# A change to a kernel

A Trainium2 kernel in Tile for eight cores. Each change is traced through the code before it is run; then its result is given, and at the end why.

## The inputs

From the reference program:

~~~python
kernel_name = 'mk_seq_preln_d2_jaxref_r8_a04901'
~~~

The reference program's inputs, by name, type and shape, before any split over the cores:

~~~text
L0_attn_x: bfloat16 [4, 512, 256]
L0_attn_W_q: bfloat16 [256, 256]
L0_attn_W_k: bfloat16 [256, 256]
L0_attn_W_v: bfloat16 [256, 256]
L0_attn_W_o: bfloat16 [256, 256]
L0_ffn_Wr: bfloat16 [256, 12]
L0_ffn_br: bfloat16 [12]
L0_ffn_w1: bfloat16 [12, 256, 640]
L0_ffn_b1: bfloat16 [12, 640]
L0_ffn_w2: bfloat16 [12, 640, 256]
L0_ffn_b2: bfloat16 [12, 256]
L0_ffn_Wp1: bfloat16 [256, 128]
L0_ffn_bp1: bfloat16 [128]
L0_ffn_Wp2: bfloat16 [128, 1]
L0_ffn_bp2: bfloat16 [1]
L1_attn_kv_k: bfloat16 [32, 128, 256]
L1_attn_kv_v: bfloat16 [32, 128, 256]
L1_attn_Wq: bfloat16 [256, 256]
L1_attn_Wo: bfloat16 [256, 256]
L1_ffn_gate_w: bfloat16 [8, 256]
L1_ffn_w_gate: bfloat16 [8, 256, 176]
L1_ffn_w_up: bfloat16 [8, 256, 176]
L1_ffn_w_down: bfloat16 [8, 176, 256]
L1_ffn_shgate_w: bfloat16 [256]
L1_ffn_shw_gate: bfloat16 [256, 352]
L1_ffn_shw_up: bfloat16 [256, 352]
L1_ffn_shw_down: bfloat16 [352, 256]
~~~

## The kernel

This version passes the check below. Lines that stand in the diff are not repeated here, as marked.

~~~python
import numpy as np
import concourse.bass as bass
import concourse.tile as tile
from concourse import mybir
from concourse.masks import make_identity
from contextlib import ExitStack
BF = mybir.dt.bfloat16
HF = mybir.dt.float16
F32 = mybir.dt.float32
I32 = mybir.dt.int32
ACT = mybir.ActivationFunctionType
OP = mybir.AluOpType
AX = mybir.AxisListType
GROUP = [list(range(8))]
NH = 1760
NT = 14
def input_shard_spec():
    return {"L0_attn_x": ("core_a", None, None)}
def kernel(tc, ins, outs):
    nc = tc.nc
    PE, V, A, G = nc.tensor, nc.vector, nc.scalar, nc.gpsimd
    ins = {k: v[tuple(slice(None) for _ in v.shape)] for k, v in ins.items()}
    x = ins["L0_attn_x"]
    out = outs[0][:, :, :]
    with ExitStack() as es:
        pf = es.enter_context(tc.psum_pool(name="pf", bufs=1))
        F = lambda s, d, n: pf.tile(s, d, name=n, tag="f", bufs=1)
        const = es.enter_context(tc.sbuf_pool(name="const", bufs=1))
        wp = es.enter_context(tc.sbuf_pool(name="wp", bufs=1))
        act = es.enter_context(tc.sbuf_pool(name="act", bufs=1))
        es2 = es.enter_context(ExitStack())
        early = es2.enter_context(tc.sbuf_pool(name="early", bufs=1))
        A.preload_act_table_set("natural_log_exp_and_others")
        quarter = nc.sync.snap(nc.sync.partition_id() % 4)
        xb = early.tile([128, 4, 2, 256], BF, name="xb")
        xo = x.rearrange("g (c p) d -> c p g d", p=128)
        for j in range(4):
            idx = quarter if j == 0 else nc.sync.snap((quarter + j) % 4)
            nc.sync.dma_start(out=xb[:, j, :, :], in_=xo[bass.ds(idx, 1)].rearrange("o p g d -> p (o g) d"))
        def load(name, shape, src, eng=nc.sync, dtype=BF, pool=None):
            t = (pool or wp).tile(shape, dtype, name=name)
            eng.dma_start(out=t[:], in_=src)
            return t
        kt2 = lambda a: a.rearrange("(k p) e -> p k e", p=128)
        wq = load("wq", [128, 2, 256], kt2(ins["L0_attn_W_q"]), nc.scalar, pool=early)
        wk = load("wk", [128, 2, 256], kt2(ins["L0_attn_W_k"]), nc.scalar, pool=early)
        wv = load("wv", [128, 2, 256], kt2(ins["L0_attn_W_v"]), nc.scalar, pool=early)
# ... lines 48 to 80 stand in the diff
        V.tensor_copy(idb[:], idf[:])
        idh = const.tile([128, 128], HF, name="idh")
# ... lines 83 to 88 stand in the diff
        V.reduce_sum(parm[:], idf[:].rearrange("p (a b d) -> p b a d", b=2, d=16), axis=AX.XY)
# ... lines 90 to 130 stand in the diff
        xTb = act.tile([128, 2, 2, 128], HF, name="xTb")
        mwf = act.tile([128, 2, 12], F32, name="mwf")
        mwT = act.tile([12, 2, 128], HF, name="mwT")
        qe = act.tile([128, 2, 2, 2, 128], HF, name="qe")
        b1T = act.tile([128, 60], F32, name="b1T")
        wqT = act.tile([128, 2, 256], BF, name="wqT")
        woT = act.tile([128, 2, 256], BF, name="woT")
        g9 = act.tile([128, 2, 9], F32, name="g9")
# ... lines 139 to 205 stand in the diff
            qp = pt_([128, 2, 128], F32, "qp")
# ... lines 207 to 212 stand in the diff
        def ffn(g, ph, sp, tail):
# ... lines 214 to 257 stand in the diff
            V.tensor_scalar(cmb[:, 0:8], cf[:], s2[:], 0.5, OP.mult, OP.mult)
            V.tensor_scalar(cmb[:, 8:9], sg[:], 0.25, 0.25, OP.mult, OP.add)
# ... lines 260 to 265 stand in the diff
            cbs = sp.tile([128, NT, 128], HF, name=f"cbs{g}")
            for c in range(4):
                n = min(4, NT - c * 4)
# ... lines 269 to 274 stand in the diff
                    V.tensor_copy(cbs[:, c * 4:c * 4 + n, :], cb[:])
                yield
            h3 = sp.tile([128, NT, 128], HF, name=f"h3{g}")
            for tt in range(7):
                gu = ph([128, 2, 2, 128], F32, "gu")
                rs = [128 if 2 * tt + i < 13 else 96 for i in range(2)]
                for i in range(2):
                    t = 2 * tt + i
                    cs = slice(t * 128, t * 128 + rs[i])
                    for k in range(2):
# ... lines 285 to 306 stand in the diff
            with tc.collective(replica_groups=GROUP, shared_outs=[ev[:]], sems=1) as cc:
                (recv,) = cc.sems
                cc.remote_dma_broadcast_einops(ev[:], x4[:], remote_sem=recv, repeat="R p f -> S p R f")
                cc.wait_inc(recv, 16, acquire=[ev[:]])
            ov = out.rearrange("(a b) (c p) d -> b p a c d", b=2, p=128)
            for a in range(2):
                nc.sync.dma_start(out=ov[g, :, a], in_=ev[:, a * 4:(a + 1) * 4, :])
            yield
        with tc.psum_pool(name="pre", bufs=1) as ps, tc.sbuf_pool(name="a0", bufs=1) as sp:
            T = lambda shape, dt, name: ps.tile(shape, dt, name=name, tag="t", bufs=2)
            M = lambda shape, dt, name: ps.tile(shape, dt, name=name, tag="m", bufs=3)
# ... lines 318 to 324 stand in the diff
                for k in range(2):
                    for e in range(2):
                        PE.transpose(tp[:, e, k * 128:(k + 1) * 128], w[:, k, e * 128:(e + 1) * 128], idb[:])
                wT[nm] = sp.tile([128, 2, 256], BF, name=f"w{nm}T")
                A.copy(wT[nm][:], tp[:])
            wa = sp.tile([128, 2, 256], HF, name="wa")
            wvo = sp.tile([128, 2, 256], HF, name="wvo")
            for dst, l, r in ((wa, wT["q"], wT["k"]), (wvo, wT["v"], wo)):
                mp = M([128, 2, 256], F32, "mpw")
                for d in range(2):
                    for e in range(2):
                        PE.matmul(mp[:, d, :], l[:, e, d * 128:(d + 1) * 128], r[:, e, :], start=(e == 0), stop=(e == 1))
                A.copy(dst[:], mp[:])
            wrf = sp.tile([128, 2, 12], F32, name="wrf")
            brf = sp.tile([1, 12], F32, name="brf")
            st = sp.tile([128, 2, 24], F32, name="stt")
            def ktrans(c):
                for k in range(2):
                    ktp = K([128, 512], BF, "ktp")
                    for j in range(4):
                        PE.transpose(ktp[:, j * 128:(j + 1) * 128], kraw[c][:, j, k * 128:(k + 1) * 128], idb[:])
                    if k == 0:
                        A.copy(kT1[:, k, c * 512:(c + 1) * 512], ktp[:])
                    else:
                        V.tensor_copy(kT1[:, k, c * 512:(c + 1) * 512], ktp[:])
            def l0(g):
                xnT = sp.tile([128, 2, 512], HF, name=f"xnT{g}")
                tp = T([128, 2, 4, 128], HF, "tpx")
                for k in range(2):
                    for j in range(4):
                        PE.transpose(tp[:, k, j, :], xn[:, g, j, k * 128:(k + 1) * 128], idh[:])
                V.tensor_copy(xnT[:, 0, :], tp[:, 0, :, :].rearrange("p j t -> p (j t)"))
                A.copy(xnT[:, 1, :], tp[:, 1, :, :].rearrange("p j t -> p (j t)"))
                yield
                qp = M([128, 2, 128], F32, "qp0")
                for d in range(2):
                    for k in range(2):
                        PE.matmul(qp[:, d, :], wa[:, k, d * 128:(d + 1) * 128], xnT[:, k, 0:128], start=(k == 0), stop=(k == 1))
                q2 = sp.tile([128, 2, 128], HF, name=f"q2{g}")
                V.tensor_copy(q2[:], qp[:])
                yield
                s = M([128, 512], F32, "s0")
                for k in range(2):
                    PE.matmul(s[:], q2[:, k, :], xnT[:, k, :], start=(k == 0), stop=(k == 1))
                nmx = sp.tile([128, 1], F32, name=f"nmx{g}")
                V.reduce_max(nmx[:], s[:], axis=AX.X)
                V.tensor_scalar(nmx[:], nmx[:], -1.0 / 16.0, None, OP.mult)
                p0 = sp.tile([128, 4, 128], HF, name=f"p0{g}")
                zz = sp.tile([128, 1], F32, name=f"zz{g}")
                A.activation(p0[:].rearrange("p j t -> p (j t)"), s[:], ACT.Exp, bias=nmx[:], scale=1.0 / 16.0, accum_out=zz[:])
                rz = sp.tile([128, 1], F32, name=f"rz{g}")
                V.reciprocal(rz[:], zz[:])
                yield
                tp = T([128, 4, 128], HF, "tpp")
                for j in range(4):
                    PE.transpose(tp[:, j, :], p0[:, j, :], idh[:])
                pT0 = sp.tile([128, 4, 128], HF, name=f"pT0{g}")
                V.tensor_copy(pT0[:], tp[:])
                yield
                ox = M([128, 2, 128], F32, "ox")
                for d in range(2):
                    for j in range(4):
                        PE.matmul(ox[:, d, :], xn[:, g, j, d * 128:(d + 1) * 128], pT0[:, j, :], start=(j == 0), stop=(j == 3))
                oxs = sp.tile([128, 2, 128], HF, name=f"oxs{g}")
                A.copy(oxs[:], ox[:])
                yield
                o0 = M([128, 256], F32, "o0")
                for d in range(2):
                    PE.matmul(o0[:], oxs[:, d, :], wvo[:, d, :], start=(d == 0), stop=(d == 1))
# ... lines 394 to 400 stand in the diff
                xTf = sp.tile([128, 2, 128], F32, name=f"xTf0{g}")
                V.tensor_copy(xTf[:], tp[:])
                A.copy(xTb[:, g, :, :], tp[:])
                yield
                lp = T([128, 12], F32, "lp")
                for k in range(2):
                    PE.matmul(lp[:], xTf[:, k, :], wrf[:, k, :], start=(k == 0), stop=False)
                PE.matmul(lp[:], onesf[0:1, :], brf[:], start=False, stop=True)
                lg = sp.tile([128, 12], F32, name=f"lg0{g}")
                V.tensor_copy(lg[:], lp[:])
                m8 = sp.tile([128, 8], F32, name=f"m80{g}")
                V.max(m8[:], lg[:])
                nm = sp.tile([128, 1], F32, name=f"nm0{g}")
                V.tensor_scalar(nm[:], m8[:, 0:1], -1.0, None, OP.mult)
                ex = sp.tile([128, 12], F32, name=f"ex0{g}")
                z = sp.tile([128, 1], F32, name=f"z0{g}")
                A.activation(ex[:], lg[:], ACT.Exp, bias=nm[:], accum_out=z[:])
                V.tensor_scalar(st[:, g, 12:24], lg[:], m8[:, 2:3], None, OP.is_ge)
                rz2 = sp.tile([128, 1], F32, name=f"rz2{g}")
                V.reciprocal(rz2[:], z[:])
                V.tensor_scalar(ex[:], ex[:], -1.0, None, OP.add)
                sl = sp.tile([128, 12], F32, name=f"sl0{g}")
                A.activation(sl[:], ex[:], ACT.Exp, scale=rz2[:])
                s3 = sp.tile([128, 1], F32, name=f"s3{g}")
                V.scalar_tensor_tensor(st[:, g, 0:12], sl[:], 1.0, st[:, g, 12:24], OP.mult, OP.mult, accum_out=s3[:])
                V.reciprocal(s3[:], s3[:])
                V.tensor_scalar(st[:, g, 0:12], st[:, g, 0:12], s3[:], None, OP.mult)
                yield
            gens = [l0(0), l0(1)]
            step = 0
            live = [0, 1]
            started = [True, False]
            while live:
                for g in list(live):
                    if g == 1 and step < 1:
                        continue
                    try:
                        next(gens[g])
                    except StopIteration:
                        live.remove(g)
# ... lines 441 to 449 stand in the diff
            mine = sp.tile([1, 24], F32, name="mine")
            every = sp.tile([1, 8, 24], F32, name="every")
            V.tensor_copy(mine[:], sps[:])
            with tc.collective(replica_groups=GROUP, shared_outs=[every[:]], sems=1) as cc:
# ... lines 454 to 510 stand in the diff
                s = [ps.tile([128, 2, 512], F32, name="s", tag="s", bufs=3) for _ in range(2)]
                for kk in range(4):
                    kt = kq * 4 + kk
# ... lines 514 to 522 stand in the diff
                if kq == 0:
                    og[g, hg] = ps.tile([128, 128], F32, name="og", tag="og", bufs=1)
                o = og[g, hg]
                for kk in range(4):
                    kt = kq * 4 + kk
                    for j in range(4):
                        PE.matmul(o[j * 32:(j + 1) * 32, :], vp[:, kt, hf * 8 + 2 * j + par, :], p[j // 2][:, j % 2, kk * 128:(kk + 1) * 128],
                                  start=(kt == 0), stop=(kt == 31), tile_position=(0, j * 32))
                if kq == 7:
                    osb = sp.tile([128, 128], F32, name="osb", tag="osb", bufs=2)
                    V.tensor_copy(osb[:], o[:])
                    ot = pf.tile([128, 4, 32], F32, name="ot", tag="f")
                    PE.transpose(ot[:].rearrange("p h d -> p (h d)"), osb[:], idf[:])
# ... lines 536 to 565 stand in the diff
~~~

## The check

Each version is built for the chip and then run in the instruction-level simulator with its race detector on. The run must end, and the outputs must be finite and agree with the reference within bounds. A version can fail by a data race, a semaphore race, a deadlock, NaN or inf, wrong values, a read of memory that it has not written, or a refusal by the build. The simulator fills memory that was never written with NaN and refuses most reads of bytes that still belong to an earlier tile. Tile gives a tile its slot at its first write; tiles of one tag take their slots in the order in which the code first writes them, while other ready work may be reordered; a deadlock over slots is found when the kernel is built. The race detector takes semaphore waits and drains, with what follows from them, as order. Queue order serves between TensorE's matmuls and transposes, except in the row-tile case below; on another engine it does not order a compute instruction's write after an earlier compute instruction's read, whatever the distance. It also counts as data races, when nothing orders them, two engines on one PSUM bank and 32-partition quadrant, reads included; two matmuls from different row tiles of one tiling mode into one bank and quadrant; and two Pool instructions in which different Q7 cores both read or both write the same 16 partitions, the cores being counted from each operand's start partition. A wait on an engine's compute instruction covers its earlier compute instructions. Most reads of SBUF or PSUM bytes last written under another tensor's name are refused, padding included.

## Change 1, to the kernel above

~~~diff
--- before.py
+++ after.py
@@ -48,33 +48,45 @@
         wo = load("wo", [128, 2, 256], kt2(ins["L0_attn_W_o"]), nc.scalar, pool=early)
         kf = ins["L1_attn_kv_k"].rearrange("n b d -> (n b) d").rearrange("(p t) d -> p t d", t=32)
         vf = ins["L1_attn_kv_v"].rearrange("n b d -> (n b) d").rearrange("(p t) d -> p t d", t=32)
-        kraw, vraw = [], []
+        kraw, vraw, w1, w2, bulk = [None] * 8, [None] * 8, [None] * 12, [None] * 12, []
+        def big(out_, in_):
+            d = nc.sync.dma_start(out=out_, in_=in_)
+            if len(bulk) >= 3:
+                tc.add_manual_dep(d.ins, bulk[-3].ins.name, mybir.DependencyInfo(mybir.DependencyClass.Sync, mybir.DependencyReason.DATA))
+            bulk.append(d)
+        def load_kv(dst, src, c):
+            t = early.tile([128, 4, 256], BF, name="kv", tag="kv", bufs=8)
+            big(t[:], src[:, c * 4:(c + 1) * 4, :])
+            dst[c] = t
+        def load_w(e):
+            w1[e] = wp.tile([128, 2, 640], BF, name=f"w1_{e}")
+            big(w1[e][:], kt2(ins["L0_ffn_w1"][e]))
+            w2[e] = wp.tile([128, 5, 256], BF, name=f"w2_{e}")
+            big(w2[e][:], ins["L0_ffn_w2"][e].rearrange("(t p) h -> p t h", p=128))
+        wr = load("wr", [128, 2, 12], kt2(ins["L0_ffn_Wr"]), nc.scalar)
+        br = load("br", [1, 12], ins["L0_ffn_br"].rearrange("(o e) -> o e", o=1), nc.scalar)
+        b1 = load("b1", [60, 128], ins["L0_ffn_b1"].rearrange("e (t p) -> (e t) p", p=128), nc.scalar)
+        for c in range(4):
+            load_kv(kraw, kf, c)
+        for e in range(5):
+            load_w(e)
+        for c in range(4, 8):
+            load_kv(kraw, kf, c)
+        for e in range(5, 9):
+            load_w(e)
+        b2 = load("b2", [12, 256], ins["L0_ffn_b2"])
+        wp1 = load("wp1", [128, 2, 128], kt2(ins["L0_ffn_Wp1"]))
+        bp1 = load("bp1", [1, 128], ins["L0_ffn_bp1"].rearrange("(o p) -> o p", o=1))
+        wp2 = load("wp2", [1, 128], ins["L0_ffn_Wp2"].rearrange("p o -> o p"))
+        bp2 = load("bp2", [1, 1], ins["L0_ffn_bp2"].rearrange("(p o) -> p o", o=1))
+        wq1 = load("wq1", [128, 2, 256], kt2(ins["L1_attn_Wq"]), pool=early)
+        wo1 = load("wo1", [128, 2, 256], kt2(ins["L1_attn_Wo"]), pool=early)
+        gw = load("gw", [8, 256], ins["L1_ffn_gate_w"], pool=early)
+        shg = load("shg", [1, 256], ins["L1_ffn_shgate_w"].rearrange("(o d) -> o d", o=1), pool=early)
+        for e in range(9, 12):
+            load_w(e)
         for c in range(8):
-            kr = early.tile([128, 4, 256], BF, name="kr", tag="kr", bufs=3)
-            nc.sync.dma_start(out=kr[:], in_=kf[:, c * 4:(c + 1) * 4, :])
-            kraw.append(kr)
-            if c == 1:
-                wr = load("wr", [128, 2, 12], kt2(ins["L0_ffn_Wr"]))
-                br = load("br", [1, 12], ins["L0_ffn_br"].rearrange("(o e) -> o e", o=1))
-                b1 = load("b1", [60, 128], ins["L0_ffn_b1"].rearrange("e (t p) -> (e t) p", p=128))
-                b2 = load("b2", [12, 256], ins["L0_ffn_b2"])
-        w1, w2 = [], []
-        for e in range(12):
-            w1.append(load(f"w1_{e}", [128, 2, 640], kt2(ins["L0_ffn_w1"][e])))
-            w2.append(load(f"w2_{e}", [128, 5, 256], ins["L0_ffn_w2"][e].rearrange("(t p) h -> p t h", p=128)))
-            if e == 3:
-                wp1 = load("wp1", [128, 2, 128], kt2(ins["L0_ffn_Wp1"]))
-                bp1 = load("bp1", [1, 128], ins["L0_ffn_bp1"].rearrange("(o p) -> o p", o=1))
-                wp2 = load("wp2", [1, 128], ins["L0_ffn_Wp2"].rearrange("p o -> o p"))
-                bp2 = load("bp2", [1, 1], ins["L0_ffn_bp2"].rearrange("(p o) -> p o", o=1))
-                wq1 = load("wq1", [128, 2, 256], kt2(ins["L1_attn_Wq"]), pool=early)
-                wo1 = load("wo1", [128, 2, 256], kt2(ins["L1_attn_Wo"]), pool=early)
-                gw = load("gw", [8, 256], ins["L1_ffn_gate_w"], pool=early)
-                shg = load("shg", [1, 256], ins["L1_ffn_shgate_w"].rearrange("(o d) -> o d", o=1), pool=early)
-        for c in range(8):
-            vr = early.tile([128, 4, 256], BF, name="vr", tag="vr", bufs=3)
-            nc.sync.dma_start(out=vr[:], in_=vf[:, c * 4:(c + 1) * 4, :])
-            vraw.append(vr)
+            load_kv(vraw, vf, c)
         idf = const.tile([128, 128], F32, name="idf")
         make_identity(nc, idf[:])
         idb = const.tile([128, 128], BF, name="idb")
@@ -83,6 +95,8 @@
         V.tensor_copy(idh[:], idf[:])
         onesf = const.tile([128, 128], F32, name="onesf")
         V.memset(onesf[:], 1.0)
+        onesb = const.tile([128, 16, 16], BF, name="onesb")
+        V.tensor_scalar(onesb[:], idf[:, 0:1].unsqueeze(1).to_broadcast([128, 16, 16]), 0.0, 1.0, OP.mult, OP.add)
         epst = const.tile([128, 1], F32, name="epst")
         V.memset(epst[:], 1e-5)
         parm = const.tile([128, 2], F32, name="parm")
@@ -90,41 +104,40 @@
         sel9f = const.tile([9, NT * 128], BF, name="sel9f")
         vp = wp.tile([128, 32, 16, 32], BF, name="vp")
         for c in range(4):
-            G.memset(vp[:, c * 8:(c + 1) * 8, :, 16:32], 1.0)
+            G.tensor_scalar(vp[:, c * 8:(c + 1) * 8, :, 16:32], onesb[:].unsqueeze(1).to_broadcast([128, 8, 16, 16]), 1.0, None, OP.mult)
         G.memset(sel9f[:], 1.0)
         G.affine_select(out=sel9f[:, 0:1408].rearrange("k (e i) -> k e i", e=8), in_=sel9f[:, 0:1408].rearrange("k (e i) -> k e i", e=8),
                         compare_op=OP.is_equal, fill=0.0, base=0, pattern=[[-1, 8], [0, 176]], channel_multiplier=1)
         G.affine_select(out=sel9f[:, 1408:1792], in_=sel9f[:, 1408:1792],
                         compare_op=OP.is_equal, fill=0.0, base=-8, pattern=[[0, 384]], channel_multiplier=1)
-        def rstd_act(var, n, pool, nm):
+        def rstd(var, n, pool, nm):
             ln = pool.tile([128, n, 1], F32, name=f"ln{nm}")
             A.activation(ln[:], var, ACT.Ln, bias=epst[:])
             rs = pool.tile([128, n, 1], F32, name=f"rs{nm}")
-            A.activation(rs[:], ln[:], ACT.Exp, scale=-0.5)
-            return rs
-        def rstd_newton(var, n, pool, nm):
-            ve = pool.tile([128, n, 1], F32, name=f"ve{nm}")
-            V.tensor_scalar(ve[:], var, 1e-5, None, OP.add)
-            y = pool.tile([128, n, 1], F32, name=f"ny{nm}")
-            V.tensor_scalar(y[:].bitcast(I32), ve[:].bitcast(I32), -0.5, float(0x5F3759DF), OP.mult, OP.add)
-            t = pool.tile([128, n, 1], F32, name=f"nt{nm}")
-            for _ in range(3):
-                V.tensor_mul(t[:], y[:], y[:])
-                V.tensor_mul(t[:], t[:], ve[:])
-                V.tensor_scalar(t[:], t[:], -0.5, 1.5, OP.mult, OP.add)
-                V.tensor_mul(y[:], y[:], t[:])
-            return y
-        def layernorm(xs, outs_, pool, nm, rstd):
+            ex = A.activation(rs[:], ln[:], ACT.Exp, scale=-0.5)
+            return rs, ex
+        def ln_stats(xs, pool, nm):
             n = len(xs)
-            st = pool.tile([128, n, 6], F32, name=f"st{nm}")
             mv = pool.tile([128, n, 2], F32, name=f"mv{nm}")
             for i, xx in enumerate(xs):
-                V.bn_stats(st[:, i, :], xx)
-                V.bn_aggr(mv[:, i, :], st[:, i, :])
-            rs = rstd(mv[:, :, 1:2], n, pool, nm)
+                st = pool.tile([128, 6], F32, name=f"st{nm}{i}")
+                V.bn_stats(st[:], xx)
+                V.bn_aggr(mv[:, i, :], st[:])
+            return mv
+        def ln_apply(xs, outs_, mv, pool, nm, act_from=99):
+            n = len(xs)
+            rs, ex = rstd(mv[:, :, 1:2], n, pool, nm)
+            if act_from < n:
+                nb = pool.tile([128, n, 1], F32, name=f"nb{nm}")
+                V.scalar_tensor_tensor(nb[:], mv[:, :, 0:1], -1.0, rs[:], OP.mult, OP.mult)
             for i, xx in enumerate(xs):
-                V.tensor_scalar(outs_[i], xx, mv[:, i, 0:1], rs[:, i, :], OP.subtract, OP.mult)
+                if i < act_from:
+                    V.tensor_scalar(outs_[i], xx, mv[:, i, 0:1], rs[:, i, :], OP.subtract, OP.mult)
+                else:
+                    A.activation(outs_[i], xx, ACT.Identity, bias=nb[:, i, :], scale=rs[:, i, :])
+            return ex
         kT1 = act.tile([128, 2, 4096], BF, name="kT1")
+        vbase = nc.vector.snap((nc.vector.partition_id() // 4) * 4)
         x1 = act.tile([128, 2, 256], F32, name="x1")
         x2 = act.tile([128, 2, 256], F32, name="x2")
         acc = act.tile([128, 2, 256], F32, name="acc")
@@ -139,67 +152,94 @@
         wp1f = act.tile([128, 2, 128], F32, name="wp1f")
         on = act.tile([128, 2, 256], HF, name="on")
         def moe(g, ph, py, on_act):
-            bp = py([128, 256], F32, "bp")
-            PE.matmul(bp[:], mwT[:, g, :], b2[:], start=True, stop=True)
-            V.tensor_copy(acc[:, g, :], bp[:])
-            yield
-            for e in range(12):
-                hr = act.tile([128, 5, 128], HF, name="hr", tag="hr", bufs=4)
-                for ts in ((0, 1, 2, 3), (4,)):
-                    hp = ph([128, len(ts), 128], F32, "hp")
-                    for i, t in enumerate(ts):
-                        for k in range(2):
-                            PE.matmul(hp[:, i, :], w1[e][:, k, t * 128:(t + 1) * 128], xTb[:, g, k, :], start=(k == 0), stop=(k == 1))
-                    for i, t in enumerate(ts):
-                        bb = b1T[:, e * 5 + t:e * 5 + t + 1]
-                        if on_act:
-                            A.activation(hr[:, t, :], hp[:, i, :], ACT.Relu, bias=bb)
-                        else:
-                            V.tensor_scalar(hr[:, t, :], hp[:, i, :], bb, 0.0, OP.add, OP.max)
+            def relu(hr, t, src, e):
+                bb = b1T[:, e * 5 + t:e * 5 + t + 1]
+                if on_act and t < 4:
+                    A.activation(hr[:, t, :], src, ACT.Relu, bias=bb)
+                else:
+                    V.tensor_scalar(hr[:, t, :], src, bb, 0.0, OP.add, OP.max)
+            def up(dst, e, t):
+                for k in range(2):
+                    PE.matmul(dst, w1[e][:, k, t * 128:(t + 1) * 128], xTb[:, g, k, :], start=(k == 0), stop=(k == 1))
+            def scale_add(src, e):
+                if e == 0:
+                    V.tensor_scalar(acc[:, g, :], src, mwf[:, g, e:e + 1], None, OP.mult)
+                else:
+                    V.scalar_tensor_tensor(acc[:, g, :], src, mwf[:, g, e:e + 1], acc[:, g, :], OP.mult, OP.add)
+            prev = None
+            for e in range(13):
+                if e < 12:
+                    hr = act.tile([128, 5, 128], HF, name="hr", tag="hr", bufs=7)
+                    hp = ph([128, 4, 128], F32, "hp")
+                    for t in range(4):
+                        up(hp[:, t, :], e, t)
                     yield
-                yp = py([128, 256], F32, "yp")
-                for t in range(5):
-                    PE.matmul(yp[:], hr[:, t, :], w2[e][:, t, :], start=(t == 0), stop=(t == 4))
-                V.scalar_tensor_tensor(acc[:, g, :], yp[:], mwf[:, g, e:e + 1], acc[:, g, :], OP.mult, OP.add)
-                yield
-        def gate_q(g, pt_, rstd, sp):
+                    for t in range(4):
+                        relu(hr, t, hp[:, t, :], e)
+                    yield
+                yp = py([128, 512], F32, "yp")
+                if e < 12:
+                    up(yp[:, 256:384], e, 4)
+                if prev is not None:
+                    for t in range(5):
+                        PE.matmul(yp[:, 0:256], prev[:, t, :], w2[e - 1][:, t, :], start=(t == 0), stop=(t == 4))
+                if e == 12:
+                    PE.matmul(yp[:, 256:512], mwT[:, g, :], b2[:], start=True, stop=True)
+                yield
+                if e < 12:
+                    relu(hr, 4, yp[:, 256:384], e)
+                if prev is not None:
+                    scale_add(yp[:, 0:256], e - 1)
+                if e == 12:
+                    V.tensor_add(acc[:, g, :], yp[:, 256:512], acc[:, g, :])
+                prev = hr
+                yield
+        def gate_q(g, pt_, sp, idle):
             pT = pt_([128, 2], F32, "pT")
             for k in range(2):
                 PE.matmul(pT[:, k:k + 1], acc[:, g, k * 128:(k + 1) * 128], onesf[:, 0:1], start=True, stop=True)
+            yield
             pTs = sp.tile([128, 2], F32, name=f"pTs{g}")
             V.tensor_scalar(pTs[:], pT[:], 1.0 / 512.0, None, OP.mult)
+            yield
             z1 = pt_([1, 128], F32, "z1")
             for k in range(2):
                 PE.matmul(z1[:], pTs[:, k:k + 1], wp1f[:, k, :], start=(k == 0), stop=(k == 1))
+            yield
             zm = sp.tile([1, 128], F32, name=f"zm{g}")
-            V.tensor_copy(zm[:], z1[:])
-            yield
-            zall = sp.tile([1, 8, 128], F32, name=f"zall{g}")
+            V.scalar_tensor_tensor(zm[:], bp1[:], 0.25, z1[:], OP.mult, OP.add)
+            yield
+            zall = sp.tile([1, 8, 128], F32, name="zall", tag="zall", bufs=1)
             with tc.collective(replica_groups=GROUP, shared_outs=[zall[:]], sems=1) as cc:
                 (recv,) = cc.sems
                 cc.remote_dma_broadcast_einops(zall[:], zm[:], remote_sem=recv, repeat="R p f -> S p R f")
                 cc.wait_inc(recv, 16, acquire=[zall[:]])
-            yield
-            base = nc.vector.snap((nc.vector.partition_id() // 4) * 4)
+            xs = sp.tile([128, 256], F32, name=f"xs{g}")
+            V.tensor_add(xs[:], acc[:, g, :], x1[:, g, :])
+            thr = sp.tile([1, 1], F32, name=f"thr{g}")
+            V.tensor_scalar(thr[:], bp2[:], -1.0, float(np.log(7.0 / 3.0)), OP.mult, OP.add)
+            for _ in range(idle):
+                yield
             zs = sp.tile([1, 128], F32, name=f"zs{g}")
-            V.reduce_sum(zs[:], zall[:, bass.ds(base, 4), :].rearrange("p r f -> p f r"), axis=AX.X)
-            V.tensor_add(zs[:], zs[:], bp1[:])
+            V.reduce_sum(zs[:], zall[:, bass.ds(vbase, 4), :].rearrange("p r f -> p f r"), axis=AX.X)
             z2 = sp.tile([1, 1], F32, name=f"z2{g}")
             V.scalar_tensor_tensor(zs[:], zs[:], 0.0, wp2[:], OP.max, OP.mult, accum_out=z2[:])
-            V.tensor_add(z2[:], z2[:], bp2[:])
-            V.tensor_scalar(z2[:], z2[:], float(np.log(7.0 / 3.0)), -0.8, OP.is_gt, OP.mult)
-            V.tensor_scalar(z2[:], z2[:], 1.0, None, OP.add)
+            V.tensor_scalar(z2[:], z2[:], thr[:], -0.8, OP.is_gt, OP.mult)
+            yield
             gp = pt_([128, 1], F32, "gp")
             PE.matmul(gp[:], onesf[0:1, :], z2[:], start=True, stop=True)
-            gg = sp.tile([128, 1], F32, name=f"gg{g}")
-            V.tensor_copy(gg[:], gp[:])
-            V.scalar_tensor_tensor(x2[:, g, :], acc[:, g, :], gg[:], x1[:, g, :], OP.mult, OP.add)
+            yield
+            V.scalar_tensor_tensor(x2[:, g, :], acc[:, g, :], gp[:], xs[:], OP.mult, OP.add)
+            mv = ln_stats([x2[:, g, :]], sp, f"c{g}")
+            yield
             yield
             xn2 = sp.tile([128, 256], HF, name=f"xn2{g}")
-            layernorm([x2[:, g, :]], [xn2[:]], sp, f"c{g}", rstd)
+            ln_apply([x2[:, g, :]], [xn2[:]], mv, sp, f"c{g}")
+            yield
             tp = pt_([128, 2, 128], HF, "tpx")
             for k in range(2):
                 PE.transpose(tp[:, k, :], xn2[:, k * 128:(k + 1) * 128], idh[:])
+            yield
             xT2 = sp.tile([128, 2, 128], HF, name=f"xT2{g}")
             V.tensor_copy(xT2[:], tp[:])
             yield
@@ -207,6 +247,7 @@
             for hf in range(2):
                 for k in range(2):
                     PE.matmul(qp[:, hf, :], wqT[:, k, hf * 128:(hf + 1) * 128], xT2[:, k, :], start=(k == 0), stop=(k == 1))
+            yield
             for par in range(2):
                 V.tensor_scalar(qe[:, g, :, par, :], qp[:], parm[:, par:par + 1], None, OP.mult)
             yield
@@ -214,44 +255,53 @@
             tp = ph([128, 2, 128], HF, "tpo")
             for k in range(2):
                 PE.transpose(tp[:, k, :], on[:, g, k * 128:(k + 1) * 128], idh[:])
+            yield
             onT = sp.tile([128, 2, 128], HF, name=f"onT{g}")
             V.tensor_copy(onT[:], tp[:])
             yield
             xp = ph([128, 256], F32, "xp")
             for k in range(2):
                 PE.matmul(xp[:], onT[:, k, :], woT[:, k, :], start=(k == 0), stop=(k == 1))
+            yield
             x3 = sp.tile([128, 256], F32, name=f"x3{g}")
             V.tensor_add(x3[:], xp[:], x2[:, g, :])
+            mv = ln_stats([x3[:]], sp, f"d{g}")
+            yield
             yield
             xn3 = sp.tile([128, 256], F32, name=f"xn3{g}")
-            layernorm([x3[:]], [xn3[:]], sp, f"d{g}", rstd_newton)
+            ex = ln_apply([x3[:]], [xn3[:]], mv, sp, f"d{g}")
+            if tail:
+                with tc.issue_after(ex.ins):
+                    A.preload_act_table_set("exp_and_others")
+            yield
             tp = ph([128, 2, 128], F32, "tpf")
             for k in range(2):
                 PE.transpose(tp[:, k, :], xn3[:, k * 128:(k + 1) * 128], idf[:])
+            yield
             xTb3 = sp.tile([128, 2, 128], HF, name=f"xTb3{g}")
             xTf = sp.tile([128, 2, 128], F32, name=f"xTf{g}")
-            if tail:
-                A.copy(xTb3[:], tp[:])
-            else:
-                V.tensor_copy(xTb3[:], tp[:])
             V.tensor_copy(xTf[:], tp[:])
+            V.tensor_copy(xTb3[:], tp[:])
             yield
             lp = ph([128, 9], F32, "lp")
             for k in range(2):
                 PE.matmul(lp[:], xTf[:, k, :], g9[:, k, :], start=(k == 0), stop=(k == 1))
+            yield
             lg = sp.tile([128, 9], F32, name=f"lg{g}")
             V.tensor_copy(lg[:], lp[:])
             m8 = sp.tile([128, 8], F32, name=f"m8{g}")
             V.max(m8[:], lg[:, 0:8])
             nm = sp.tile([128, 1], F32, name=f"nm{g}")
             V.tensor_scalar(nm[:], m8[:, 0:1], -1.0, None, OP.mult)
+            cf = sp.tile([128, 8], F32, name=f"cf{g}")
+            V.tensor_scalar(cf[:], lg[:, 0:8], m8[:, 1:2], None, OP.is_ge)
+            yield
+            yield
             ex = sp.tile([128, 8], F32, name=f"ex{g}")
             A.activation(ex[:], lg[:, 0:8], ACT.Exp, bias=nm[:])
             sg = sp.tile([128, 1], F32, name=f"sg{g}")
             A.activation(sg[:], lg[:, 8:9], ACT.Tanh, scale=0.5)
-            cf = sp.tile([128, 8], F32, name=f"cf{g}")
             s2 = sp.tile([128, 1], F32, name=f"s2{g}")
-            V.tensor_scalar(cf[:], lg[:, 0:8], m8[:, 1:2], None, OP.is_ge)
             V.scalar_tensor_tensor(cf[:], ex[:], 1.0, cf[:], OP.mult, OP.mult, accum_out=s2[:])
             V.reciprocal(s2[:], s2[:])
             cmb = sp.tile([128, 9], HF, name=f"cmb{g}")
@@ -260,6 +310,7 @@
             yield
             ctp = ph([9, 128], HF, "ctp")
             PE.transpose(ctp[:], cmb[:], idh[:])
+            yield
             cT = sp.tile([9, 128], HF, name=f"cT{g}")
             V.tensor_copy(cT[:], ctp[:])
             yield
@@ -269,6 +320,7 @@
                 cb = ph([128, n, 128], F32, "cb")
                 for i in range(n):
                     PE.matmul(cb[:, i, :], sel9f[:, (c * 4 + i) * 128:(c * 4 + i + 1) * 128], cT[:], start=True, stop=True)
+                yield
                 if tail:
                     A.copy(cbs[:, c * 4:c * 4 + n, :], cb[:])
                 else:
@@ -285,22 +337,25 @@
                         PE.matmul(gu[0:rs[i], 0, i, :], wg[:, k, cs], xTb3[:, k, :], start=(k == 0), stop=(k == 1))
                     for k in range(2):
                         PE.matmul(gu[0:rs[i], 1, i, :], wu[:, k, cs], xTb3[:, k, :], start=(k == 0), stop=(k == 1))
+                yield
                 parts = [(0, 2, 128)] if rs[1] == 128 else [(0, 1, 128), (1, 2, 96)]
                 for a, b, r in parts:
-                    th_ = sp.tile([128, 2, 128], HF, name=f"th{g}", tag=f"th{g}", bufs=2)
+                    sl = slice(2 * tt + a, 2 * tt + b)
+                    th_ = sp.tile([128, 2, 128], HF, name=f"th{g}", tag=f"th{g}", bufs=3)
                     A.activation(th_[0:r, a:b, :], gu[0:r, 0, a:b, :], ACT.Tanh, scale=0.5)
-                    h1 = sp.tile([128, 2, 128], HF, name=f"h1{g}", tag=f"h1{g}", bufs=2)
+                    h1 = sp.tile([128, 2, 128], HF, name=f"h1{g}", tag=f"h1{g}", bufs=3)
                     V.scalar_tensor_tensor(h1[0:r, a:b, :], th_[0:r, a:b, :], 1.0, gu[0:r, 0, a:b, :], OP.add, OP.mult)
-                    h2 = sp.tile([128, 2, 128], HF, name=f"h2{g}", tag=f"h2{g}", bufs=2)
-                    V.tensor_mul(h2[0:r, a:b, :], gu[0:r, 1, a:b, :], cbs[0:r, 2 * tt + a:2 * tt + b, :])
-                    V.tensor_mul(h3[0:r, 2 * tt + a:2 * tt + b, :], h1[0:r, a:b, :], h2[0:r, a:b, :])
+                    V.tensor_mul(h3[0:r, sl, :], h1[0:r, a:b, :], gu[0:r, 1, a:b, :])
+                    V.tensor_mul(h3[0:r, sl, :], h3[0:r, sl, :], cbs[0:r, sl, :])
                 yield
             yo = ph([128, 256], F32, "yo")
             for t in range(NT):
                 r = 128 if t < 13 else 96
                 PE.matmul(yo[:], h3[0:r, t, :], wd[0:r, t, :], start=(t == 0), stop=(t == NT - 1))
-                if t % 4 == 3:
+                if t in (4, 9):
                     yield
+                    yield
+            yield
             x4 = sp.tile([128, 256], BF, name=f"x4{g}")
             V.tensor_add(x4[:], yo[:], x3[:])
             ev = sp.tile([128, 8, 256], BF, name=f"ev{g}")
@@ -318,7 +373,9 @@
             K = lambda shape, dt, name: ps.tile(shape, dt, name=name, tag="k", bufs=2)
             xn = sp.tile([128, 2, 4, 256], HF, name="xn")
             for g in range(2):
-                layernorm([xb[:, j, g, :] for j in range(4)], [xn[:, g, j, :] for j in range(4)], sp, f"a{g}", rstd_act)
+                xs_ = [xb[:, j, g, :] for j in range(4)]
+                mv = ln_stats(xs_, sp, f"a{g}")
+                ln_apply(xs_, [xn[:, g, j, :] for j in range(4)], mv, sp, f"a{g}", act_from=2)
             wT = {}
             for nm, w in (("q", wq), ("k", wk), ("v", wv)):
                 tp = T([128, 2, 256], BF, "tpw")
@@ -394,7 +451,8 @@
                 V.scalar_tensor_tensor(x1[:, g, :], o0[:], rz[:], xb[:, 0, g, :], OP.mult, OP.add)
                 yield
                 xn1 = sp.tile([128, 256], F32, name=f"xn1{g}")
-                layernorm([x1[:, g, :]], [xn1[:]], sp, f"b{g}", rstd_act)
+                mv = ln_stats([x1[:, g, :]], sp, f"b{g}")
+                ln_apply([x1[:, g, :]], [xn1[:]], mv, sp, f"b{g}")
                 tp = T([128, 2, 128], F32, "tpf")
                 for k in range(2):
                     PE.transpose(tp[:, k, :], xn1[:, k * 128:(k + 1) * 128], idf[:])
@@ -441,9 +499,11 @@
                 if step == 0:
                     V.tensor_copy(wrf[:], wr[:])
                     V.tensor_copy(brf[:], br[:])
-                if step < 8:
-                    ktrans(step)
                 step += 1
+            V.tensor_copy(wp1f[:], wp1[:])
+            btp = T([128, 60], BF, "btp")
+            PE.transpose(btp[:], b1[:], idb[0:60, 0:60])
+            V.tensor_copy(b1T[:], btp[:])
             sps = T([1, 24], F32, "sps")
             for g in range(2):
                 PE.matmul(sps[:], onesf[:, 0:1], st[:, g, :], start=(g == 0), stop=(g == 1))
@@ -454,57 +514,66 @@
                 (recv,) = cc.sems
                 cc.remote_dma_broadcast_einops(every[:], mine[:], remote_sem=recv, repeat="R p f -> S p R f")
                 cc.wait_inc(recv, 16, acquire=[every[:]])
-            btp = T([128, 60], BF, "btp")
-            PE.transpose(btp[:], b1[:], idb[0:60, 0:60])
-            V.tensor_copy(b1T[:], btp[:])
-            tot = sp.tile([1, 24], F32, name="tot")
-            V.reduce_sum(tot[:], every[:].rearrange("p r f -> p f r"), axis=AX.X)
-            V.tensor_scalar(tot[:, 12:24], tot[:, 12:24], 1.0, None, OP.max)
-            we = sp.tile([1, 12], F32, name="we")
-            V.reciprocal(we[:], tot[:, 12:24])
-            V.tensor_mul(we[:], we[:], tot[:, 0:12])
-            wps = T([128, 12], F32, "wps")
-            PE.matmul(wps[:], onesf[0:1, :], we[:], start=True, stop=True)
+            wps = T([128, 24], F32, "wps")
+            for r in range(8):
+                PE.matmul(wps[:], onesf[0:1, :], every[:, r, :], start=(r == 0), stop=(r == 7))
             web = sp.tile([128, 12], F32, name="web")
-            V.tensor_copy(web[:], wps[:])
-            mtp = T([12, 2, 128], F32, "mtp")
+            V.tensor_scalar(web[:], wps[:, 12:24], 1.0, None, OP.max)
+            V.reciprocal(web[:], web[:])
+            V.tensor_mul(web[:], web[:], wps[:, 0:12])
             for g in range(2):
                 V.tensor_mul(mwf[:, g, :], st[:, g, 12:24], web[:])
-                PE.transpose(mtp[:, g, :], mwf[:, g, :], idf[:])
-            V.tensor_copy(mwT[:], mtp[:])
-            for _ in moe(0, M, K, True):
+            def prep():
+                mtp = T([12, 2, 128], F32, "mtp")
+                for g in range(2):
+                    PE.transpose(mtp[:, g, :], mwf[:, g, :], idf[:])
+                V.tensor_copy(mwT[:], mtp[:])
+                yield
+                for c in range(8):
+                    G.tensor_copy(vp[:, c * 4:(c + 1) * 4, :, 0:16], vraw[c][:].rearrange("p t (h d) -> p t h d", d=16))
+                for c in range(8):
+                    ktrans(c)
+                    yield
+                for dst, w in ((wqT, wq1), (woT, wo1)):
+                    tp = T([128, 2, 256], BF, "tpw1")
+                    for jt in range(2):
+                        for it in range(2):
+                            PE.transpose(tp[:, it, jt * 128:(jt + 1) * 128], w[:, jt, it * 128:(it + 1) * 128], idb[:])
+                    V.tensor_copy(dst[:], tp[:])
+                    yield
+                tp = T([128, 2, 10], BF, "tp9")
+                for k in range(2):
+                    PE.transpose(tp[:, k, 0:8], gw[:, k * 128:(k + 1) * 128], idb[0:8, 0:8])
+                    PE.transpose(tp[:, k, 8:9], shg[:, k * 128:(k + 1) * 128], idb[0:1, 0:1])
+                V.tensor_copy(g9[:], tp[:, :, 0:9])
+                yield
+            extra = prep()
+            moe_a = moe(0, M, K, True)
+            moe_b = moe(1, F, F, False)
+            done = object()
+            for n, _ in enumerate(moe_a):
+                if n % 4 == 3:
+                    next(extra, done)
+            for _ in extra:
                 pass
-            V.tensor_copy(wp1f[:], wp1[:])
-            for dst, w in ((wqT, wq1), (woT, wo1)):
-                tp = T([128, 2, 256], BF, "tpw1")
-                for jt in range(2):
-                    for it in range(2):
-                        PE.transpose(tp[:, it, jt * 128:(jt + 1) * 128], w[:, jt, it * 128:(it + 1) * 128], idb[:])
-                V.tensor_copy(dst[:], tp[:])
-            tp = T([128, 2, 10], BF, "tp9")
-            for k in range(2):
-                PE.transpose(tp[:, k, 0:8], gw[:, k * 128:(k + 1) * 128], idb[0:8, 0:8])
-                PE.transpose(tp[:, k, 8:9], shg[:, k * 128:(k + 1) * 128], idb[0:1, 0:1])
-            V.tensor_copy(g9[:], tp[:, :, 0:9])
-            for c in range(8):
-                G.tensor_copy(vp[:, c * 4:(c + 1) * 4, :, 0:16], vraw[c][:].rearrange("p t (h d) -> p t h d", d=16))
-            for _ in gate_q(0, T, rstd_act, act):
-                pass
+            for n, _ in enumerate(gate_q(0, T, act, 1)):
+                if n < 12:
+                    next(moe_b)
         es2.close()
-        fw = es.enter_context(tc.sbuf_pool(name="fw", bufs=1))
+        fw = es.enter_context(tc.sbuf_pool(name="fw", bufs=1, reuse_waits="tile"))
         wg = fw.tile([128, 2, NH], BF, name="wg")
         wu = fw.tile([128, 2, NH], BF, name="wu")
         for e in range(8):
-            nc.sync.dma_start(out=wg[:, :, e * 176:(e + 1) * 176], in_=kt2(ins["L1_ffn_w_gate"][e]))
-            nc.sync.dma_start(out=wu[:, :, e * 176:(e + 1) * 176], in_=kt2(ins["L1_ffn_w_up"][e]))
-        nc.sync.dma_start(out=wg[:, :, 1408:], in_=kt2(ins["L1_ffn_shw_gate"]))
-        nc.sync.dma_start(out=wu[:, :, 1408:], in_=kt2(ins["L1_ffn_shw_up"]))
+            big(wg[:, :, e * 176:(e + 1) * 176], kt2(ins["L1_ffn_w_gate"][e]))
+            big(wu[:, :, e * 176:(e + 1) * 176], kt2(ins["L1_ffn_w_up"][e]))
+        big(wg[:, :, 1408:], kt2(ins["L1_ffn_shw_gate"]))
+        big(wu[:, :, 1408:], kt2(ins["L1_ffn_shw_up"]))
         wd = fw.tile([128, NT, 256], BF, name="wd")
-        nc.sync.dma_start(out=wd[:, 0:11, :], in_=ins["L1_ffn_w_down"].rearrange("e h d -> (e h) d").rearrange("(t p) d -> p t d", p=128))
-        nc.sync.dma_start(out=wd[:, 11:13, :], in_=ins["L1_ffn_shw_down"][0:256].rearrange("(t p) d -> p t d", p=128))
-        nc.sync.dma_start(out=wd[0:96, 13, :], in_=ins["L1_ffn_shw_down"][256:352])
-        A.preload_act_table_set("exp_and_others")
-        with tc.psum_pool(name="pS", bufs=1) as ps, tc.sbuf_pool(name="a3", bufs=1) as sp:
+        big(wd[:, 0:11, :], ins["L1_ffn_w_down"].rearrange("e h d -> (e h) d").rearrange("(t p) d -> p t d", p=128))
+        big(wd[:, 11:13, :], ins["L1_ffn_shw_down"][0:256].rearrange("(t p) d -> p t d", p=128))
+        big(wd[0:96, 13, :], ins["L1_ffn_shw_down"][256:352])
+        with tc.psum_pool(name="pS", bufs=1, reuse_waits="tile") as ps, tc.sbuf_pool(name="a3", bufs=1, reuse_waits="tile") as sp, \
+                tc.manual_schedule(engines={mybir.EngineType.PE, mybir.EngineType.Activation, mybir.EngineType.DVE}):
             og = {}
             def scores(g, hg, kq):
                 hf, par = hg // 2, hg % 2
@@ -514,9 +583,10 @@
                     for j in range(4):
                         PE.matmul(s[j // 2][:, j % 2, kk * 128:(kk + 1) * 128], kT1[j * 32:(j + 1) * 32, hf, kt * 128:(kt + 1) * 128],
                                   qe[j * 32:(j + 1) * 32, g, hf, par, :], start=True, stop=True, tile_position=(j * 32, 0))
-                p = [sp.tile([128, 2, 512], BF, name="p", tag="p", bufs=6) for _ in range(2)]
-                for b in range(2):
-                    A.activation(p[b][:], s[b][:], ACT.Exp, scale=0.25)
+                return s
+            def expo(s):
+                p = sp.tile([128, 2, 512], BF, name="p", tag="p", bufs=6)
+                A.activation(p[:], s[:], ACT.Exp, scale=0.25)
                 return p
             def pv(g, hg, kq, p):
                 hf, par = hg // 2, hg % 2
@@ -536,30 +606,30 @@
                     zr = sp.tile([128, 4, 1], F32, name="zr", tag="zr", bufs=2)
                     V.reciprocal(zr[:], ot[:, :, 16:17])
                     V.tensor_mul(on[:, g, :].rearrange("p (f j b d) -> p f b j d", f=2, j=4, b=2)[:, hf, par], ot[:, :, 0:16], zr[:].to_broadcast([128, 4, 16]))
-            def filler_a():
-                yield from moe(1, F, F, False)
-                yield from gate_q(1, F, rstd_newton, act)
+            def filler():
+                yield from moe_b
+                yield from gate_q(1, F, act, 7)
             units = [(g, hg, kq) for g in range(2) for hg in range(4) for kq in range(8)]
-            fill = filler_a()
-            done = object()
-            pend = None
-            for u, (g, hg, kq) in enumerate(units):
-                if u == 32:
+            fill = filler()
+            s = scores(*units[0])
+            p = [expo(s[0]), expo(s[1])]
+            for u, unit in enumerate(units):
+                if u == 31:
                     for _ in fill:
                         pass
-                    fill = None
-                p = scores(g, hg, kq)
-                if pend:
-                    pv(*pend)
-                pend = (g, hg, kq, p)
                 if u == 33:
                     fill = ffn(0, F, sp, False)
-                if fill is not None:
-                    for _ in range(2):
-                        next(fill, done)
-            pv(*pend)
-            for _ in fill:
-                pass
-        with tc.psum_pool(name="pt4", bufs=6) as ps, tc.sbuf_pool(name="a4", bufs=1) as sp:
+                if u + 1 < len(units):
+                    s = scores(*units[u + 1])
+                next(fill, done)
+                pv(*unit, p)
+                if u + 1 < len(units):
+                    p = [expo(s[0])]
+                    next(fill, done)
+                    p.append(expo(s[1]))
+                else:
+                    for _ in fill:
+                        pass
+        with tc.psum_pool(name="pt4", bufs=6, reuse_waits="tile") as ps, tc.sbuf_pool(name="a4", bufs=1, reuse_waits="tile") as sp:
             for _ in ffn(1, lambda s, d, n: ps.tile(s, d, name=n, tag="f4", bufs=6), sp, True):
                 pass
~~~

### Trace

1. The diff in order.
   - Loads: `kraw` and `vraw` share tag "kv", `bufs=8`. `big` chains DMAs three apart.
   - `onesb` feeds a Pool `tensor_scalar` into `vp[..., 16:32]`.
   - Layernorm is split into `ln_stats` and `ln_apply`; `rstd_newton` goes.
   - `moe` has 13 trips, four yields per expert; `hr` has 7 slots; `yp` is a full bank, [128,512] F32.
   - `gate_q` and `ffn` gain yields; `zall` has one slot; `h2` goes.
   - The `every` sum moves to PE. `prep` carries ktrans and the weight transposes. `moe_b` starts beside `gate_q(0)`.
   - `pS` runs under `tc.manual_schedule` for PE, Activation and DVE; the unit loop is reordered.

2. Loads. Slots 0 to 7 of "kv" hold `kraw[0..7]`; `vraw[c]` takes a slot back once `ktrans(c)` has read its old tile. Can the Pool copies, written before `ktrans(c)`, close a cycle? They wait for `vraw`, which waits for PE transposes. Those transposes need only `kraw`, `idb` and tag "k", and are evacuated by ACT and V. Nothing there waits for these Pool copies. This part is outside the manual block, so ready work may pass. No cycle.

3. `big`: the dependency goes from a DMA to the one three earlier. For `vraw[0]` that is an earlier weight load with no slot wait. All edges point backwards, and the `vraw` waits end in `ktrans`. The `wg` loads come later in the chain. Closed.

4. Operands. `onesb` comes from finite `idf` times 0 plus 1, so it is all ones, written before Pool reads it. Pool touches SBUF only. `V.tensor_mul(h3, h1, gu[...])` has one PSUM tensor. `x2` takes `acc`, pointer scalar `gp` in PSUM, and `xs`; the Trainium skill's PSUM page does not count pointer scalars towards the one PSUM input. `zm` reads `bp1` and PSUM `z1`: one PSUM input.

5. Sums. `wps` adds eight rows: columns 0:12 weights, 12:24 counts. max, reciprocal and multiply give the former ratio. `zm` carries 0.25·bp1, and four cores of a group give bp1 once. The threshold log(7/3) − bp2 matches the old test, and `-0.8` then `+acc+x1` in `xs` gives 1 + z2 as the gate. Values agree.

6. `moe`, one bank of `yp`. At e=3: `up` writes columns 256:384 with start at k=0 and stop at k=1; then the `w2` group starts in 0:256. The second start clears bits over the bank, but the first group is already complete and its data stays. At e=12 columns 256:512 hold the bias product after the first group has ended. First trip: `prev` is None, only `up` runs. `acc` at e=0 is written, not added. `mwT` is written by `prep` at n=3, read by `moe_a` in its 49th step. Closed.

7. Space in `pS`. `s` is [128,2,512] F32 = 4096 bytes, 2 banks, `bufs=3`: 6 banks. `og`: 1. `pf` tag "f": 1. Total 8. So tag "f" has exactly one slot, shared by `moe_b`, `gate_q(1)`, `ffn(0)` and by `ot` in `pv`.

8. Does the filler hold that slot when `pv` asks for it? Count the steps of `moe_b`. One expert: step 1 writes `hp` and yields; step 2 runs the relus and yields; step 3 writes `yp` and yields; step 4 reads `yp` (`relu(hr, 4, ...)`, `scale_add`) and yields. After odd steps an "f" tile is live; after even steps none.

9. Start phase. `gate_q(0, T, act, 1)` yields: after `pT`, `pTs`, `z1`, `zm`: 4; idle: 5; after `z2`: 6; after `gp`: 7; after `mv`: 8 and 9; after `ln_apply`: 10; after the transposes: 11; after `xT2`: 12; after `qp`: 13; after `qe`: 14. `if n < 12: next(moe_b)` runs 12 times, so e=0,1,2 are finished and "f" is free on entry.

10. Unit loop: `scores`, `next(fill, done)`, `pv`, `expo`, `next(fill, done)`, `expo`. u=0: the first next is step 1 of e=3, so `hp` is live during `pv`; harmless, kq=0 takes no `ot`. The second next runs the relus. u=3: the first next is the 7th, step 3 of e=4, `yp` live.

11. u=7 is (0,0,7). Nexts before it: 7·2 = 14; the one ahead of `pv` is the 15th, which is step 3 of e=6: `yp` is written on PE and not yet read. `pv` then reaches `if kq == 7`: `V.tensor_copy(osb[:], o[:])`, `ot = pf.tile(..., tag="f")`, `PE.transpose(ot...)`. The first write of `ot` needs the slot of `yp`.

12. Who frees `yp`? Its readers `relu(hr, 4, yp[:, 256:384], e)` and `scale_add(yp[:, 0:256], e - 1)`, both on V. They are traced in the 16th next, after `pv`. On V, `pv` has already placed `V.reciprocal(zr[:], ot[:, :, 16:17])` and the `on` multiply, both readers of `ot`.

13. Could the two readers of `yp` be pulled ahead? Previously they could: tags keep their order and other ready work moves. Now the block names PE, Activation and DVE in `tc.manual_schedule(...)`, which by its name and argument holds those engines to the written order. Then V stands at the reciprocal, which needs the transpose; the transpose needs the slot; the slot needs V's later relu and add. This is a closed circle.

14. Does another turn escape it? u=15 has its first next at number 31, again odd, again a live tile. `ffn` keeps `yo` live across two yields at t=4 and t=9, so it cannot be relied on to have the slot free either. The circle at u=7 depends on no timing.

15. The forecast. Values, operands and the load chain close. The collectives' own handshakes are generated, and nothing in them changes but `zall`'s slot. What stays open is the single "f" slot at u=7, on every schedule if DVE keeps the written order. A deadlock over slots is found at the build, before any simulated access. The remaining doubt is whether the manual block is strict about order.

Verdict before the run: it deadlocks (chance of passing: 17 in 100).

### Result

The version deadlocked.

~~~text
concourse.bass_interp.DeadlockException: Deadlock detected!
Tile ot_1565 (needed by I-1566, InstMatmult from kernel.py::605) is waiting for a slot of tag 'f' of pool 'pf' (bufs=1); all of that tag's slots are held by yp_1539.
If the tiles on a line above must be live at the same time, raise bufs= for their tag or give some of them another tag.
Core 0, ins I-1568, InstReciprocal from kernel.py::607 deadlocked waiting for instruction I-1566, InstMatmult from kernel.py::605 to complete in instruction I-1568
Core 0, ins I-1569, InstTensorTensor from kernel.py::608 deadlocked waiting for instruction I-1566, InstMatmult from kernel.py::605 to complete in instruction I-1569
Core 0, ins I-1569, InstTensorTensor from kernel.py::608 deadlocked waiting for instruction I-1568, InstReciprocal from kernel.py::607 to complete in instruction I-1569
Core 0, ins I-1572, InstTensorScalarPtr from kernel.py::160 deadlocked waiting for instruction I-1569, InstTensorTensor from kernel.py::608 to start in instruction I-1572
Core 0, ins I-1573, InstTensorScalarPtr from kernel.py::168 deadlocked waiting for instruction I-1572, InstTensorScalarPtr from kernel.py::160 to start in instruction I-1573
Core 0, ins I-1578, InstMatmult from kernel.py::584 deadlocked waiting for instruction I-1566, InstMatmult from kernel.py::605 to start in instruction I-1578
Core 0, ins I-1579, InstMatmult from kernel.py::584 deadlocked waiting for instruction I-1578, InstMatmult from kernel.py::584 to start in instruction I-1579
Core 0, ins I-1580, InstMatmult from kernel.py::584 deadlocked waiting for instruction I-1579, InstMatmult from kernel.py::584 to start in instruction I-1580
Core 0, ins I-1581, InstMatmult from kernel.py::584 deadlocked waiting for
~~~

## Trying a fix

Steps 11 to 13 hold: `ot_1565` (transpose I-1566) lacks the "f" slot of `yp_1539`, whose readers I-1572 and I-1573 queue behind I-1568 and I-1569. `ot` needs a slot outside the filler's; tag "og" is free after the `osb` copy. The printed message is cut.

~~~diff
--- before.py
+++ after.py
@@ -602,5 +602,5 @@
                     osb = sp.tile([128, 128], F32, name="osb", tag="osb", bufs=2)
                     V.tensor_copy(osb[:], o[:])
-                    ot = pf.tile([128, 4, 32], F32, name="ot", tag="f")
+                    ot = ps.tile([128, 4, 32], F32, name="ot", tag="og", bufs=1)
                     PE.transpose(ot[:].rearrange("p h d -> p (h d)"), osb[:], idf[:])
                     zr = sp.tile([128, 4, 1], F32, name="zr", tag="zr", bufs=2)
~~~

The `osb` copy precedes the transpose, so `og` has ended when `ot` takes its slot, and both readers of `ot` precede the next `og`. Both tiles have 512 bytes per partition, so the total stays at 8 banks, and only the filler uses "f" now. For `s`, each tile from the fourth on waits for an `expo` written before it. What remains is a fault that the deadlock hid, for example in the pools reused by tile, the collectives of the filler, or numerics. Chance of passing: 72 in 100.

The patched version passed the check.

The run confirms that `ot` in tag "og" removes the deadlock and that no fault hid behind it in the simulator; the patched version was not run on a chip. The patch cures the fault for the check and keeps the change's interleaving. It gives up one overlap: the next `og` now waits for the reciprocal and multiply that read `ot`, where the `osb` copy alone freed the slot before. No other place needs mending.

## Why change 1 failed

A tile of a one-slot tag waits for the readers of the tile before it, so on an engine kept in written order those readers must come first. The slot rule comes from the check and the message, the order on DVE from `tc.manual_schedule` and the message. Before the change, `moe` traced each `hp` and `yp` and their readers between the same two yields, and nothing fixed the order.

On a chip. The build stops while the instructions are being ordered, so no program exists and nothing reaches a chip.

The trace in hindsight. The forecast was right, and steps 11 to 13 decided it. The recount agrees: 12 nexts beside `gate_q(0)`, then 2·7 + 1 = 15, and 15 = 3·4 + 3, the third step of e=6. Step 13 rested on a reading of the name `tc.manual_schedule`; the wait of I-1572 on the start of I-1569 settles that doubt. The circle foreseen at u=15 was not run. The patched version has none there, since `ot` no longer asks for the slot that the filler holds.

To carry over. When a change fixes the written order of an engine and interleaves generators over one tag, count the steps to each place that takes a slot. On that engine the readers of the tile whose slot is taken must be written before the first instruction that waits, directly or through others, for the new tile's first write.
